# A change to a kernel

A Trainium2 kernel in raw Bass. Each change is traced through the code before it is run; then its result is given, and at the end why.

## The inputs

The reference program's inputs, by name, type and shape:

~~~text
L0_attn_inputs: float32 [2, 2048, 1024]
L0_attn_conv_w: float32 [3, 1024, 768]
L0_attn_conv_b: float32 [768]
L0_attn_wq: float32 [256, 16, 64]
L0_attn_bq: float32 [16, 64]
L0_attn_wk: float32 [256, 16, 64]
L0_attn_bk: float32 [16, 64]
L0_attn_wv: float32 [256, 16, 64]
L0_attn_bv: float32 [16, 64]
L0_attn_wo: float32 [16, 64, 256]
L0_attn_bo: float32 [256]
L0_attn_proj_w: float32 [256, 1024]
L0_attn_proj_b: float32 [1024]
L0_ffn_W_base: float32 [1024, 1024]
L0_ffn_b_base: float32 [1024]
L0_ffn_W_gate: float32 [8, 1024]
L0_ffn_W_thr: float32 [1, 1024]
L0_ffn_b_thr: float32 [1]
L0_ffn_A: float32 [8, 16, 1024]
L0_ffn_B: float32 [8, 1024, 16]
~~~

## The kernel

This version passes the check below. Parts that the changes do not touch are left out, as marked.

~~~python
from contextlib import ExitStack
import numpy as np
import concourse.bass as bass
from concourse import mybir
F32 = mybir.dt.float32
F32R = mybir.dt.float32r
ALU = mybir.AluOpType
ACT = mybir.ActivationFunctionType
AX_X = mybir.AxisListType.X
P = 128
BATCH, SEQ, DM = 2, 2048, 1024
TOK = BATCH * SEQ
TAPS = 3
WB = 256
HEADS, DH = 16, 64
# ... lines 16 to 18 left out
ST = 512
NST = TOK // ST
ST_SEQ = SEQ // ST
BLK = ST // P
NBLK = TOK // P
CC = DM // P
CF = 3 * WB // P
# ... lines 26 to 28 left out
XS = 4
WCOLS = DM + ER + EXPERTS + 2
GATE0 = DM + ER
BANKS = ((0, 512), (512, 896), (896, WCOLS))
SWEEPS = 2
UNITS = SWEEPS * NST
SF = CF // SWEEPS
PROD = TAPS + 1
# ... lines 37 to 42 left out
MAX_THRESHOLD, SCALING = 1.0 / 8.0, 2.0
HI, LO = 0, 1
PASSES = ((HI, HI), (HI, LO), (LO, HI))
class AttentionStart:
    V, Q, K = (4, 6), (0, 2), (2, 4)
    WV, WQ, WK, WO = range(4)
    NW = KC * HE
    def __init__(self, ctx, nc):
        def sb(name, shape, dt):
            return ctx.enter_context(nc.sbuf_tensor(name, shape, dt))
        def sem(name):
            return ctx.enter_context(nc.semaphore(name))
        NW, TILE = self.NW, CF * ST
        self.arena = sb("weights", [P, ARENA], F32R)
        self.stage = sb("weight_stage", [P, NW], F32)
        self.craw = sb("conv_tile", [P, CF, ST], F32)
        self.out = sb("features_out", [P, SF, ST], F32)
# ... lines 60 to 64 left out
        self.w = [self.arena[:, a:a + 2 * NW].rearrange("p (i n) -> p i n", i=2) for a in self.start]
        self.cs = self.arena[:, 6 * NW:6 * NW + 2 * TILE].rearrange("p (i f n) -> p i f n", i=2, f=CF)
        self.bias_loaded = sem("attn_bias_loaded")
        self.stage_loaded = sem("weight_stage_loaded")
        self.wq_loaded = sem("wq_loaded")
        self.w_hi, self.w_lo = sem("attn_w_hi"), sem("attn_w_lo")
# ... lines 71 to 74 left out
def conv_phase(nc, xT, conv_w, conv_b, convT, attn, attn_w, q_bias, k_bias, v_bias, o_bias):
    COLS = SF * P
    PAIRS = ST // 2
    LAST_UNIT = UNITS - 1
    with ExitStack() as ctx:
        def sb(name, shape, dt):
            return ctx.enter_context(nc.sbuf_tensor(name, shape, dt))
        def sem(name):
            return ctx.enter_context(nc.semaphore(name))
# ... lines 84 to 92 stand in the diff
        mid = sb("conv_mid", [P, SF, 2, PAIRS], F32)
        midmix = sb("conv_mid_mixed", [P, SF, 2, PAIRS], F32)
        out = attn.out
        bias = sb("conv_bias", [P, CF], F32)
        acc = [[ctx.enter_context(nc.psum_tensor(f"conv_acc{f}{i}", [P, 2, PAIRS], F32)) for i in range(2)]
# ... lines 98 to 104 stand in the diff
        x_used = sem("x_used")
        acc_done = sem("conv_acc_done")
        mid_ready, mid_mixed = sem("conv_mid_ready"), sem("conv_mid_mixed")
        out_ready = sem("conv_out_ready")
        stored = attn.stored
        def wait_free(eng, a, b):
            wait_used(eng, LAST_UNIT, (b - 1) * CC // ARENA)
        def wait_used(eng, u, c):
            if c == CC - 1:
                eng.wait_ge(acc_done, SF * (u + 1))
            else:
                eng.wait_ge(x_used, (CC - 1) * u + c + 1)
        def wait_slot(eng, u, c):
            if c >= XS:
                wait_used(eng, u, c - XS)
            elif not (isinstance(u, int) and u == 0):
                wait_used(eng, u - 1, c + CC - XS)
        block = ctx.enter_context(nc.Block())
        @block.sync
        def _(sp):
            def unit(t, sweep, u):
                for c in range(CC):
                    if c >= XS or not (isinstance(u, int) and u == 0):
                        sp.wait_ge(x_mix, CC * u + c - XS + 1)
                    sp.dma_start(xraw[:, c % XS, :, :], xT[t, c]).then_inc(x_loaded[c % XS], 16)
                    if sweep is not None:
                        n = CC * sweep + c
                        if n >= 2:
                            sp.wait_ge(w_lo, 2 * (n - 1))
                        sp.dma_start(wraw[:, n % 2, :, :], conv_w[sweep, c]).then_inc(w_loaded[n % 2], 16)
                    if c == CC - 1 and not (isinstance(u, int) and u == 0):
                        store(u - 1)
            def store(u):
                sp.wait_ge(out_ready, SF * u + SF)
                sp.dma_start(convT[u], out[:]).then_inc(stored, 16)
            sp.dma_start(bias[:], conv_b).then_inc(bias_loaded, 16)
            for sweep in range(SWEEPS):
                unit(0, sweep, NST * sweep)
                with sp.Fori(1, NST - 1) as t:
                    unit(t, None, NST * sweep + t)
                if sweep == SWEEPS - 1:
                    sp.dma_start(attn.stage[:], attn_w[attn.WV]).then_inc(attn.stage_loaded, 16)
                    sp.wait_ge(w_lo, 2 * SWEEPS * CC)
                    sp.dma_start(wq_raw, attn_w[attn.WQ]).then_inc(attn.wq_loaded, 16)
                    sp.wait_ge(stored, 16 * (NST + 1))
                    for i in range(SWEEPS):
                        sp.dma_start(attn.craw[:, i * SF:(i + 1) * SF, :], convT[i * NST]).then_inc(attn.c_loaded, 16)
                    for b, src in ((attn.bq, q_bias), (attn.bk, k_bias), (attn.bv, v_bias.partition_broadcast(P)),
                                   (attn.bo, o_bias)):
                        sp.dma_start(b[:], src).then_inc(attn.bias_loaded, 16)
                unit(NST - 1, None, NST * sweep + NST - 1)
            for n, before in ((attn.WK, attn.WV), (attn.WO, attn.WK)):
                sp.wait_ge(attn.w_lo, before + 1)
                sp.dma_start(attn.stage[:], attn_w[n]).then_inc(attn.stage_loaded, 16)
            store(LAST_UNIT)
        @block.gpsimd
        def _(pool):
# ... lines 162 to 174 stand in the diff
            nc.gpsimd.affine_select(out=attn.ident[:], in_=attn.ident[:], compare_op=ALU.not_equal, fill=1.0, base=0,
# ... lines 176 to 197 stand in the diff
                        act.wait_ge(mid_mixed, 2 * (SF * (u - 1) + f + 1))
                    nc.scalar.activation(mid[:, f, 0, :], acc[f][1][:, 0, :], ACT.Identity,
                                         bias=bias[:, SF * sweep + f:SF * sweep + f + 1]).then_inc(mid_ready, 1)
# ... lines 201 to 213 stand in the diff
                        split_attn(attn.WV, attn.stage[:], attn.stage_loaded, 16)
                    if c == CC - 1:
                        split_attn(attn.WQ, wq_raw, attn.wq_loaded, 16)
                        split_attn(attn.WK, attn.stage[:], attn.stage_loaded, 32)
                        act.wait_ge(attn.c_loaded, 16 * SWEEPS)
                        wait_free(act, attn.start[attn.WK], attn.start[attn.WO])
                        for a, b in (attn.V, attn.Q, attn.K):
                            nc.scalar.activation(attn.cs[:, HI, a:b, :], attn.craw[:, a:b, :], ACT.Copy).then_inc(attn.c_hi, 1)
            def split_attn(n, raw, loaded, count):
# ... lines 223 to 229 stand in the diff
                with act.Fori(NST * sweep + 2, NST * (sweep + 1) - 1) as u:
                    unit(u, None, sweep)
                unit(NST * (sweep + 1) - 1, None, sweep, sweep == SWEEPS - 1)
            copy_mid(LAST_UNIT, SWEEPS - 1)
        @block.vector
        def _(dve):
            def mix(u, c):
                even, odd, src = xraw[:, c % XS, 0, :], xraw[:, c % XS, 1, :], xraw[:, c % XS, :, :]
                dst = xmix[:, c % 2, :, :]
                if c >= 2 or not (isinstance(u, int) and u == 0):
                    dve.wait_ge(x_lo, CC * u + c - 1)
                dve.wait_ge(x_loaded[c % XS], 16 * (CC // XS * u + c // XS + 1))
                nc.vector.tensor_tensor(dst[:, 0:2, :], src[:, :, 0:PAIRS], src[:, :, 1:PAIRS + 1], ALU.subtract)
                nc.vector.tensor_tensor(dst[:, 2, :], odd[:, 0:PAIRS], even[:, 1:PAIRS + 1], ALU.add)
                nc.vector.tensor_tensor(dst[:, 3, :], even[:, 1:PAIRS + 1], odd[:, 0:PAIRS],
                                        ALU.subtract).then_inc(x_mix, 1)
            def split_x(u, c):
                dve.wait_ge(x_hi, CC * u + c + 1)
# ... lines 248 to 258 stand in the diff
                for f in range(SF):
                    count = SF * u + f + 1
                    dve.wait_ge(mid_ready, 2 * count)
                    nc.vector.tensor_tensor(midmix[:, f, 0, :], mid[:, f, 0, :], mid[:, f, 1, :],
                                            ALU.add).then_inc(mid_mixed, 1)
                    nc.vector.tensor_tensor(midmix[:, f, 1, :], mid[:, f, 0, :], mid[:, f, 1, :],
                                            ALU.subtract).then_inc(mid_mixed, 1)
                    dve.wait_ge(mid_mixed, 2 * count)
                    nc.vector.tensor_tensor(out[:, f, 0:ST:2], midmix[:, f, 0, :], acc[f][0][:, 0, :], ALU.add)
                    nc.vector.tensor_tensor(out[:, f, 1:ST:2], midmix[:, f, 1, :], acc[f][0][:, 1, :],
# ... lines 269 to 283 stand in the diff
                        split_attn(attn.WV, attn.stage[:])
                    if c == CC - 1:
                        split_attn(attn.WQ, wq_raw)
                        split_attn(attn.WK, attn.stage[:])
                        for n, (a, b) in enumerate((attn.V, attn.Q, attn.K)):
                            dve.wait_ge(attn.c_hi, n + 1)
                            nc.vector.tensor_tensor(attn.cs[:, LO, a:b, :], attn.craw[:, a:b, :],
                                                    attn.cs[:, HI, a:b, :].bitcast(F32), ALU.subtract).then_inc(attn.c_lo, 1)
            def split_attn(n, raw):
                dve.wait_ge(attn.w_hi, n + 1)
                nc.vector.tensor_tensor(attn.w[n][:, LO, :], raw, attn.w[n][:, HI, :].bitcast(F32),
                                        ALU.subtract).then_inc(attn.w_lo, 1)
            mix(0, 0)
            for sweep in range(SWEEPS):
                unit(NST * sweep, sweep)
                unit(NST * sweep + 1, None)
                with dve.Fori(NST * sweep + 2, NST * (sweep + 1) - 1) as u:
                    unit(u, None)
                unit(NST * (sweep + 1) - 1, None, sweep == SWEEPS - 1)
# ... lines 303 to 325 stand in the diff
                unit(NST * sweep, sweep)
                with pe.Fori(NST * sweep + 1, NST * (sweep + 1)) as u:
                    unit(u, None)
class FfnStart:
    EARLY = 2
    def __init__(self, ctx, nc, attn, proj_w, ffn_w, lora_b):
        def sb(name, shape, dt):
            return ctx.enter_context(nc.sbuf_tensor(name, shape, dt))
        def sem(name):
            return ctx.enter_context(nc.semaphore(name))
        def parts(a, n):
            return attn.arena[:, a:a + 2 * n].rearrange("p (i n) -> p i n", i=2)
        early = sb("ffn_weights", [P, self.EARLY, 2, WCOLS], F32R)
        wq = attn.start[attn.WQ]
        self.wp = [parts(attn.start[attn.WV] + 2 * DM * k, DM) for k in range(KC)]
# ... lines 341 to 346 stand in the diff
        self.B_NUMBER = self.EARLY
        self.weights = f[:self.EARLY] + [(lora_b, self.wb, DM)] + p + f[self.EARLY:]
        self.AFTER_V, self.AFTER_QK = self.EARLY + 1, self.EARLY + 1 + KC
        raw = attn.craw[:].rearrange("p f n -> p (f n)")
        self.xt = raw[:, 0:2 * DM].rearrange("p (i n) -> p i n", i=2)
        self.yr = raw[:, 2 * DM:2 * DM + 2 * KC * P].rearrange("p (i k n) -> p i k n", i=2, k=KC)
        self.ys = sb("y_split", [P, 2, 2, KC, P], F32R)
        self.pb = sb("proj_b_rows", [P, DM], F32)
        self.w_loaded = [sem(f"ffn_w_loaded{i}") for i in range(2)]
        self.w_hi, self.w_lo = sem("ffn_w_hi"), sem("ffn_w_lo")
# ... lines 357 to 362 left out
def attention_phase(nc, convT, attn, yT, ffn, x, y_blocks, proj_b):
    PAIRS = NST * HP
    with ExitStack() as ctx:
        def sb(name, shape, dt):
            return ctx.enter_context(nc.sbuf_tensor(name, shape, dt))
        def psum(name):
            return ctx.enter_context(nc.psum_tensor(name, [P, ST], F32))
        def sem(name):
            return ctx.enter_context(nc.semaphore(name))
# ... lines 372 to 391 left out
        def wo(part, s, cols):
            return w[attn.WO][:, part, :].rearrange("p (k n) -> p k n", k=HP)[:, s, cols]
        w_hi, w_lo = attn.w_hi, attn.w_lo
# ... lines 395 to 406 left out
        V, Q, K = attn.V, attn.Q, attn.K
        V_SPLIT, QK_SPLIT = 4, 5
        def pair(t, s):
            return HP * t + s
        def exists(t, s):
            return not isinstance(t, int) or 0 <= pair(t, s) < PAIRS
# ... lines 413 to 424 left out
        def _(sp):
            def load_conv(t):
                sp.wait_ge(c_lo, 3 * t)
                for sweep in range(2):
                    part = slice(sweep * CF // 2, (sweep + 1) * CF // 2)
# ... lines 430 to 458 left out
        def _(act):
# ... lines 460 to 465 left out
            def exp(g, s):
                for j in range(2):
                    act.wait_ge(ntop_ready, 2 * g + j + 1)
                    for i in range(j * BLK, (j + 1) * BLK):
                        last = nc.scalar.activation(probs[:, s % 2, i, :], probs[:, s % 2, i, :], ACT.Exp,
# ... lines 471 to 484 left out
            def split_ffn(n):
                _, dst, cols = ffn.weights[n]
# ... lines 487 to 491 left out
                nc.scalar.activation(dst[:, HI, :], ffn.stage[n % 2][:, 0:cols], ACT.Copy,
                                     scale=SCALING if n == ffn.B_NUMBER else 1.0).then_inc(ffn.w_hi, 1)
# ... lines 494 to 531 left out
        def _(dve):
# ... lines 533 to 543 left out
            def mask_max(g, s):
                for j in range(2):
                    dve.wait_ge(s_done, 2 * g + j + 1)
                    dve.sem_inc(scores_seen, 1)
                    heads = slice(j * BLK, (j + 1) * BLK)
                    for b in range(BLK):
                        i = j * BLK + b
                        last = nc.vector.tensor_tensor_reduce(
                            out=probs[:, s % 2, i, :], in0=ps_s[j][:, b * P:(b + 1) * P], in1=mask[:], scale=1.0,
                            scalar=LOWEST, op0=ALU.add, op1=ALU.max, accum_out=top[:, s % 2, i:i + 1])
                    last.then_inc(masked, 1)
                    dve.wait_ge(masked, 2 * g + j + 1)
                    nc.vector.tensor_scalar(ntop[:, s % 2, heads], top[:, s % 2, heads], -SCORE_SCALE, None,
                                            ALU.mult).then_inc(ntop_ready, 1)
            def normalize(g, s):
# ... lines 559 to 561 left out
                nc.vector.tensor_tensor(probs[:, s % 2, :, :], probs[:, s % 2, :, :],
                                        inv[:, s % 2, :].unsqueeze(2).broadcast_to([P, 2 * BLK, P]),
                                        ALU.mult).then_inc(normed, 1)
# ... lines 565 to 567 left out
            def heads_out(g, s):
                dve.wait_ge(o_hi, g + 1)
                nc.vector.tensor_tensor(oT[:, s % 2, LO, :], ps_o[:], oT[:, s % 2, HI, :].bitcast(F32),
                                        ALU.subtract).then_inc(o_lo, 1)
            def split_ffn(n):
                _, dst, cols = ffn.weights[n]
                raw, hi, lo = ffn.stage[n % 2][:, 0:cols], dst[:, HI, :].bitcast(F32), dst[:, LO, :]
                dve.wait_ge(ffn.w_hi, n + 1)
                if n == ffn.B_NUMBER:
                    nc.vector.scalar_tensor_tensor(out=lo, in0=raw, scalar=SCALING, in1=hi, op0=ALU.mult,
                                                   op1=ALU.subtract).then_inc(ffn.w_lo, 1)
                else:
                    nc.vector.tensor_tensor(lo, raw, hi, ALU.subtract).then_inc(ffn.w_lo, 1)
            def split_y():
                for i in range(2):
                    dve.wait_ge(ffn.y_hi, i + 1)
                    nc.vector.tensor_tensor(ffn.ys[:, i, LO, :, :], ffn.yr[:, i, :, :],
                                            ffn.ys[:, i, HI, :, :].bitcast(F32), ALU.subtract).then_inc(ffn.y_lo, 1)
            def tile(t):
                for s in range(HP):
                    normalize(pair(t, s), s)
                    if s == V_SPLIT and exists(t, HP):
# ... lines 590 to 599 stand in the diff
                    if exists(t, s - 1):
                        heads_out(pair(t, s - 1), s - 1)
                    if is_last(t):
                        for n in FFN_STEPS[s]:
# ... lines 604 to 606 left out
            dve.wait_ge(attn.bias_loaded, 64)
            v_out(0, 0, slice(0, ST))
            k_out(0, 0)
            v_out(1, 1, slice(0, ST))
            k_out(1, 1)
            dve.wait_ge(attn.masks, 2)
            mask_max(0, 0)
            for b in range(2, BLK):
                v_out(b, b, slice(0, ST))
            dve.wait_ge(w_hi, attn.WO + 1)
            nc.vector.tensor_tensor(w[attn.WO][:, LO, :], attn.stage[:], w[attn.WO][:, HI, :].bitcast(F32),
                                    ALU.subtract).then_inc(w_lo, 1)
# ... lines 619 to 622 left out
        def _(pe):
            def project_v(n, b, cols):
# ... lines 625 to 627 left out
                for kc in range(KC):
                    for a, c in PASSES:
                        last = nc.tensor.matmul(ps_v[:], cs[:, a, V[0] + kc, b * P:(b + 1) * P], wqkv(attn.WV, c, kc, cols),
# ... lines 631 to 633 left out
            def project_qk(g, s, copied=None, count=0):
                for n, (weight, part, out) in enumerate(((attn.WQ, Q, ps_qt), (attn.WK, K, ps_kt))):
# ... lines 636 to 638 left out
                    for kc in range(KC):
                        for a, c in PASSES:
                            last = nc.tensor.matmul(out[:], wqkv(weight, a, kc, slice(s * P, (s + 1) * P)),
# ... lines 642 to 644 left out
            def make_scores(g, s, first):
# ... lines 646 to 649 left out
                for j in range(2):
                    rows = slice(j * DH, (j + 1) * DH)
                    for b in range(BLK):
                        cols = slice(b * P, (b + 1) * P)
                        last = nc.tensor.matmul(ps_s[j][:, cols], qT[rows, s % 2, cols], kT[rows, s % 2, cols],
                                                start=True, stop=True)
                    last.then_inc(s_done, 1)
            def transpose_probs(g, s, projected):
# ... lines 658 to 660 left out
                for j, out in enumerate((ps_qt, ps_kt)):
                    for b in range(BLK):
                        last = nc.tensor.transpose(out[:, b * P:(b + 1) * P], probs[:, s % 2, j * BLK + b, :], ident[:])
                    last.then_inc(t_done, 1)
            def weigh_v(g, s, groups, first):
# ... lines 666 to 670 left out
                for j in range(2):
                    head = slice((2 * s + j) * DH, (2 * s + j + 1) * DH)
                    for b in range(BLK):
                        cols = slice(b * P, (b + 1) * P)
                        last = nc.tensor.matmul(ps_o[j * DH:(j + 1) * DH, cols], v[:, b, head], probsT[:, j, cols],
                                                start=True, stop=True)
                last.then_inc(o_done, 1)
            def add_out(t, g, s, first):
# ... lines 679 to 681 left out
                for m in range(KC):
                    for i, (a, c) in enumerate(PASSES):
                        last = nc.tensor.matmul(ps_y[m][:], wo(a, s, slice(m * P, (m + 1) * P)), oT[:, s % 2, c, :],
# ... lines 685 to 710 left out
            pe.wait_ge(w_lo, attn.WK + 1)
            pe.wait_ge(c_lo, 3)
            project_v(0, 0, slice(0, ST))
            project_qk(0, 0)
            project_v(1, 1, slice(0, ST))
            project_qk(1, 1, (q_ready, k_ready), 1)
            make_scores(0, 0, True)
            for b in range(2, BLK):
                project_v(b, b, slice(0, ST))
            pe.wait_ge(attn.masks, 2)
            tiles(pe, tile)
            weigh_v(PAIRS - 1, HP - 1, pair(NST, 0), False)
            for g in (PAIRS - 2, PAIRS - 1):
                add_out(NST - 1, g, g % HP, False)
def ffn_phase(nc, x, yT, ffn, b_base, b_thr, out):
    with ExitStack() as ctx:
        def sb(name, shape, dt):
            return ctx.enter_context(nc.sbuf_tensor(name, shape, dt))
        def psum(name):
            return ctx.enter_context(nc.psum_tensor(name, [P, ST], F32))
        def sem(name):
            return ctx.enter_context(nc.semaphore(name))
        wp, wf, wb = ffn.wp, ffn.wf, ffn.wb
        pb, bb = ffn.pb, sb("base_b_rows", [P, DM], F32)
        bt = sb("thr_b", [P, 2], F32)
        ident = sb("identity2", [P, P], F32)
# ... lines 737 to 743 stand in the diff
        mv = sb("ln_mean_var", [P, 2, 2], F32)
        var_eps, rstd = sb("ln_var_eps", [P, 2], F32), sb("ln_rstd", [P, 2], F32)
        minus_half, eps = sb("minus_half", [P, 1], F32), sb("eps", [P, 1], F32)
        hg = sb("h_and_gate", [P, LAST - P], F32)
# ... lines 748 to 753 left out
        wsum = sb("gate_sum", [P, 3], F32)
        hw = sb("h_weighted", [P, ER], F32)
        hT = sb("h_weighted_T", [P, 2, P], F32R)
        ps_a = [psum("ps_a0"), psum("ps_a1")]
        ps_f = [[psum(f"ps_f{i}{n}") for n in range(3)] for i in range(2)]
        HT0 = LAST
        bias_loaded, bt_ready = sem("ffn_bias_loaded"), sem("thr_b_negated")
# ... lines 761 to 764 left out
        res1_ready, res2_ready = sem("res1_ready"), sem("res2_ready")
        ln1_step, ln2_step = sem("ln1_step"), sem("ln2_step")
# ... lines 767 to 769 left out
        x1_ready, x1b_ready = sem("x1_ready"), sem("x1b_ready")
        xT_done, xT_hi, xT_lo = sem("x1T_done"), sem("x1T_hi"), sem("x1T_lo")
        gate_done = sem("gate_done")
        base_done = sem("moe_done")
# ... lines 774 to 777 left out
        out_ready = sem("out_ready")
        stored = [sem(f"out_stored{i}") for i in range(2)]
        block = ctx.enter_context(nc.Block())
        LN_STEPS, GATE_STEPS = 3, 7
# ... lines 782 to 789 left out
        def last(n, d):
            return n is not None and n + d >= NBLK
# ... lines 792 to 815 left out
        def _(pool):
# ... lines 817 to 830 left out
            def window(i, par, n):
# ... lines 832 to 837 left out
                if not last(n, 1):
# ... lines 839 to 843 left out
            nc.gpsimd.affine_select(out=ident[:], in_=ident[:], compare_op=ALU.not_equal, fill=1.0, base=0,
                                    pattern=[[-1, P]], channel_multiplier=1).then_inc(id_ready, 1)
            inverse_root(0, 0)
            pool.wait_ge(bias_loaded, 32)
            add_base_b(0, 0, False)
            windows(pool, window)
            inverse_root(NBLK - 1, 1)
        @block.scalar
        def _(act):
            def split_y(i, par):
                act.wait_ge(y_loaded[par], 8 * (i - par) + 16)
                act.wait_ge(proj_done, 2 * (i - 1))
                nc.scalar.activation(ys[:, par, HI, :, :], yr[:, par, :, :], ACT.Copy).then_inc(y_hi, 1)
            def gate_exps(i):
                act.wait_ge(ngm_ready, i + 1)
                nc.scalar.activation(ge[:], hg[:, ER:ER + EXPERTS], ACT.Exp, bias=ngm[:, 0:1],
                                     accum_out=den[:, 0:1]).then_inc(ge_ready, 1)
                nc.scalar.activation(den[:, 1:2], hg[:, ER + EXPERTS:ER + EXPERTS + 1], ACT.Exp, scale=-1.0,
                                     bias=bt[:, 1:2]).then_inc(ge_ready, 1)
# ... lines 863 to 909 stand in the diff
                    b = min(b, DM)
# ... lines 911 to 919 stand in the diff
                                        ALU.subtract).then_inc(y_lo, 1)
            def gate(i, par):
                base = GATE_STEPS * i
                dve.wait_ge(gate_done, i + 1)
                nc.vector.tensor_copy(hg[:], ps_f[par][2][:, P:LAST]).then_inc(hg_ready, 1)
# ... lines 925 to 927 left out
                nc.vector.tensor_scalar(den[:, 1:2], den[:, 1:2], 1.0, 1.0 / MAX_THRESHOLD, ALU.add,
                                        ALU.mult).then_inc(gate_step, 1)
                dve.wait_ge(gate_step, base + 1)
                nc.vector.reciprocal(inv[:], den[:]).then_inc(gate_step, 1)
                dve.wait_ge(gate_step, base + 2)
                nc.vector.tensor_scalar(adapted[:], ge[:], inv[:, 0:1], inv[:, 1:2], ALU.mult,
                                        ALU.subtract).then_inc(gate_step, 1)
                dve.wait_ge(gate_step, base + 3)
                nc.vector.tensor_scalar(wts[:], adapted[:], 0.0, None, ALU.max).then_inc(gate_step, 1)
                dve.wait_ge(gate_step, base + 4)
                nc.vector.tensor_reduce(wsum[:, 0:1], wts[:], AX_X, ALU.add).then_inc(gate_step, 1)
                dve.wait_ge(gate_step, base + 5)
                nc.vector.scalar_tensor_tensor(out=wsum[:, 1:2], in0=wsum[:, 0:1], scalar=0.0, in1=wsum[:, 0:1],
                                               op0=ALU.is_equal, op1=ALU.add).then_inc(gate_step, 1)
                dve.wait_ge(gate_step, base + 6)
                nc.vector.reciprocal(wsum[:, 2:3], wsum[:, 1:2]).then_inc(gate_step, 1)
                dve.wait_ge(gate_step, base + 7)
                nc.vector.scalar_tensor_tensor(
                    out=hw[:].rearrange("p (e r) -> p e r", e=EXPERTS),
                    in0=hg[:, 0:ER].rearrange("p (e r) -> p e r", e=EXPERTS), scalar=wsum[:, 2:3],
                    in1=wts[:].unsqueeze(2).broadcast_to([P, EXPERTS, RANK]),
                    op0=ALU.mult, op1=ALU.mult).then_inc(hw_ready, 1)
            def split_hT(i, par):
# ... lines 951 to 988 stand in the diff
            def transpose_x1(i, par):
                pe.wait_ge(x1_ready, i + 1)
                for h in range(2):
                    for c in range(4):
# ... lines 993 to 1011 stand in the diff
                                 stop=True, skip_group_check=True).then_inc(hT_done, 1)
            def experts(i, par):
                pe.wait_ge(hT_lo, i + 1)
                for n, (a0, b0) in enumerate(BANKS):
                    b0 = min(b0, DM)
                    for k, (a, b) in enumerate(PASSES):
                        mm = nc.tensor.matmul(ps_f[par][n][:, 0:b0 - a0], hT[:, a, :], wb[:, b, a0:b0],
# ... lines 1019 to 1036 stand in the diff
    yT = nc.dram_tensor("yT_scratch", [P, KC, TOK], F32).ap()
    with ExitStack() as ctx:
        attn = AttentionStart(ctx, nc)
        conv_phase(nc, ins["xT"], ins["conv_w"], ins["conv_b"], convT, attn, ins["attn_w"], ins["q_bias"],
                   ins["k_bias"], ins["v_bias"], ins["o_bias"])
        ffn = FfnStart(ctx, nc, attn, ins["proj_w"], ins["ffn_w"], ins["lora_b"])
        attention_phase(nc, convT, attn, TileColumns(yT, ST), ffn, ins["x"], TileColumns(yT, P), ins["proj_b"])
# ... lines 1044 to 1049 left out
def kernel(**inputs):
# ... lines 1051 to 1054 left out
    padded = np.zeros((BATCH, DM, SEQ + TAPS - 1), x.dtype)
    padded[:, :, 1:SEQ + 1] = x.transpose(0, 2, 1)
    xT = np.stack([padded[t // ST_SEQ, :, (t % ST_SEQ) * ST:(t % ST_SEQ) * ST + WIN] for t in range(NST)])
# ... lines 1058 to 1089 left out
~~~

## The check

Each version is built for the chip and then run in the instruction-level simulator with its race detector on. The run must end, and the outputs must be finite and agree with the reference within bounds. A version can fail by a data race, a semaphore race, a deadlock, NaN or inf, wrong values, a read of memory that it has not written, or a refusal by the build. The simulator fills memory that was never written with NaN and refuses most reads of bytes that still belong to an earlier tile. The race detector takes semaphore waits and drains, with what follows from them, as order. Queue order serves between TensorE's matmuls and transposes, except in the row-tile case below; on another engine it does not order a compute instruction's write after an earlier compute instruction's read, whatever the distance. It also counts as data races, when nothing orders them, two engines on one PSUM bank and 32-partition quadrant, reads included; two matmuls from different row tiles of one tiling mode into one bank and quadrant; and two Pool instructions in which different Q7 cores both read or both write the same 16 partitions, the cores being counted from each operand's start partition. A wait on an engine's compute instruction covers its earlier compute instructions. Most reads of SBUF or PSUM bytes last written under another tensor's name are refused, padding included.

## Change 1, to the kernel above

~~~diff
--- before.py
+++ after.py
@@ -84,9 +84,8 @@
         w = attn.arena[:].rearrange("p (c i k n) -> p c i k n", c=CC, i=2, k=PROD)
         wraw = sb("conv_w_raw", [P, 2, TAPS, COLS], F32)
         wq_raw = wraw[:].rearrange("p i k n -> p (i k n)")[:, 0:attn.NW]
-        whalf = sb("conv_w_half", [P, TAPS, COLS], F32)
         wsum = sb("conv_w_sum", [P, COLS], F32)
-        wmix = sb("conv_w_mixed", [P, 2, COLS], F32)
+        wmix = sb("conv_w_mixed", [P, 2, 2, COLS], F32)
         xraw = sb("x_raw", [P, XS, 2, PAIRS + 1], F32)
         xmix = sb("x_mixed", [P, 2, PROD, PAIRS], F32)
         xs = sb("x_split", [P, XS, 2, PROD, PAIRS], F32R)
@@ -98,7 +97,7 @@
                for f in range(SF)]
         bias_loaded = sem("conv_bias_loaded")
         w_loaded = [sem(f"conv_w_loaded{i}") for i in range(2)]
-        w_half, w_sum, w_mix = sem("conv_w_halved"), sem("conv_w_summed"), sem("conv_w_mixed")
+        w_sum, w_mix = sem("conv_w_summed"), sem("conv_w_mixed")
         w_hi, w_lo = sem("conv_w_hi"), sem("conv_w_lo")
         x_loaded = [sem(f"x_loaded{i}") for i in range(XS)]
         x_mix, x_hi, x_lo = sem("x_mixed"), sem("x_hi"), sem("x_lo")
@@ -162,13 +161,16 @@
             nc.gpsimd.memset(attn.mask[:], 0.0).then_inc(attn.zeroed, 1)
             nc.gpsimd.memset(attn.ident[:], 0.0).then_inc(attn.zeroed, 1)
             for n in range(SWEEPS * CC):
-                pool.wait_ge(w_half, n + 1)
-                nc.gpsimd.tensor_tensor(wsum[:], whalf[:, 0, :], whalf[:, 2, :], ALU.add).then_inc(w_sum, 1)
+                raw, mix = wraw[:, n % 2, :, :], wmix[:, n % 2, :, :]
+                pool.wait_ge(w_loaded[n % 2], 16 * (n // 2 + 1))
+                if n > 0:
+                    pool.wait_ge(w_mix, 2 * n)
+                nc.gpsimd.tensor_tensor(wsum[:], raw[:, 0, :], raw[:, 2, :], ALU.add).then_inc(w_sum, 1)
                 pool.wait_ge(w_sum, n + 1)
-                if n > 0:
-                    pool.wait_ge(w_lo, 2 * n)
-                nc.gpsimd.tensor_tensor(wmix[:, 0, :], wsum[:], whalf[:, 1, :], ALU.add).then_inc(w_mix, 1)
-                nc.gpsimd.tensor_tensor(wmix[:, 1, :], wsum[:], whalf[:, 1, :], ALU.subtract).then_inc(w_mix, 1)
+                if n > 1:
+                    pool.wait_ge(w_lo, 2 * (n - 1))
+                nc.gpsimd.tensor_tensor(mix[:, 0, :], wsum[:], raw[:, 1, :], ALU.add).then_inc(w_mix, 1)
+                nc.gpsimd.tensor_tensor(mix[:, 1, :], wsum[:], raw[:, 1, :], ALU.subtract).then_inc(w_mix, 1)
             pool.wait_ge(attn.zeroed, 2)
             nc.gpsimd.affine_select(out=attn.mask[:], in_=attn.mask[:], compare_op=ALU.is_ge, fill=MASKED, base=0,
                                     pattern=[[-1, P]], channel_multiplier=1).then_inc(attn.masks, 1)
@@ -176,22 +178,22 @@
                                     pattern=[[-1, P]], channel_multiplier=1).then_inc(attn.masks, 1)
         @block.scalar
         def _(act):
-            def halve_weights(n):
-                act.wait_ge(w_loaded[n % 2], 16 * (n // 2 + 1))
-                if n > 0:
-                    act.wait_ge(w_mix, 2 * n)
-                nc.scalar.activation(whalf[:], wraw[:, n % 2, :, :], ACT.Copy, scale=0.5).then_inc(w_half, 1)
-            def split_weights(n, c):
+            def split_weights(n, c, i):
                 if n >= CC:
                     wait_used(act, NST - 1, c)
-                nc.scalar.activation(w[:, c, HI, 0:2, :], wraw[:, n % 2, 0:TAPS:2, :], ACT.Copy).then_inc(w_hi, 1)
-                act.wait_ge(w_mix, 2 * n + 2)
-                nc.scalar.activation(w[:, c, HI, 2:4, :], wmix[:], ACT.Copy).then_inc(w_hi, 1)
+                if i == 0:
+                    act.wait_ge(w_loaded[n % 2], 16 * (n // 2 + 1))
+                    nc.scalar.activation(w[:, c, HI, 0:2, :], wraw[:, n % 2, 0:TAPS:2, :], ACT.Copy).then_inc(w_hi, 1)
+                else:
+                    act.wait_ge(w_mix, 2 * n + 2)
+                    nc.scalar.activation(w[:, c, HI, 2:4, :], wmix[:, n % 2, :, :], ACT.Copy, scale=0.5).then_inc(w_hi, 1)
             def split_x(u, c):
                 act.wait_ge(x_mix, CC * u + c + 1)
                 wait_slot(act, u, c)
                 nc.scalar.activation(xs[:, c % XS, HI, :, :], xmix[:, c % 2, :, :], ACT.Copy).then_inc(x_hi, 1)
             def copy_mid(u, sweep):
+                if isinstance(u, int) and u == 0:
+                    act.wait_ge(bias_loaded, 16)
                 for f in range(SF):
                     act.wait_ge(acc_done, SF * u + f + 1)
                     if not (isinstance(u, int) and u == 0):
@@ -201,13 +203,12 @@
                     nc.scalar.activation(mid[:, f, 1, :], acc[f][1][:, 1, :], ACT.Copy).then_inc(mid_ready, 1)
             def unit(u, sweep, before, last=False):
                 for c in range(CC):
-                    if sweep is not None:
-                        halve_weights(CC * sweep + c)
                     split_x(u, c)
-                    if sweep is not None:
-                        split_weights(CC * sweep + c, c)
                     if c == 2 and before is not None:
                         copy_mid(u - 1, before)
+                    if sweep is not None:
+                        for i in range(2):
+                            split_weights(CC * sweep + c, c, i)
                     if not last:
                         continue
                     if c == CC - 2:
@@ -223,7 +224,6 @@
                 act.wait_ge(loaded, count)
                 wait_free(act, attn.start[n], attn.start[n] + 2 * attn.NW)
                 nc.scalar.activation(attn.w[n][:, HI, :], raw, ACT.Copy).then_inc(attn.w_hi, 1)
-            act.wait_ge(bias_loaded, 16)
             for sweep in range(SWEEPS):
                 unit(NST * sweep, sweep, sweep - 1 if sweep else None)
                 unit(NST * sweep + 1, None, sweep)
@@ -248,11 +248,13 @@
                 nc.vector.tensor_tensor(xs[:, c % XS, LO, :, :], xmix[:, c % 2, :, :],
                                         xs[:, c % XS, HI, :, :].bitcast(F32), ALU.subtract).then_inc(x_lo, 1)
             def split_weights(n, c):
-                for i, raw in enumerate((wraw[:, n % 2, 0:TAPS:2, :], wmix[:])):
-                    part = slice(2 * i, 2 * i + 2)
-                    dve.wait_ge(w_hi, 2 * n + i + 1)
-                    nc.vector.tensor_tensor(w[:, c, LO, part, :], raw, w[:, c, HI, part, :].bitcast(F32),
-                                            ALU.subtract).then_inc(w_lo, 1)
+                dve.wait_ge(w_hi, 2 * n + 1)
+                nc.vector.tensor_tensor(w[:, c, LO, 0:2, :], wraw[:, n % 2, 0:TAPS:2, :],
+                                        w[:, c, HI, 0:2, :].bitcast(F32), ALU.subtract).then_inc(w_lo, 1)
+                dve.wait_ge(w_hi, 2 * n + 2)
+                nc.vector.scalar_tensor_tensor(out=w[:, c, LO, 2:4, :], in0=wmix[:, n % 2, :, :], scalar=0.5,
+                                               in1=w[:, c, HI, 2:4, :].bitcast(F32), op0=ALU.mult,
+                                               op1=ALU.subtract).then_inc(w_lo, 1)
             def finish(u):
                 if not (isinstance(u, int) and u == 0):
                     dve.wait_ge(stored, 16 * u)
@@ -269,15 +271,21 @@
                                             ALU.subtract).then_inc(out_ready, 1)
             def unit(u, sweep, last=False):
                 for c in range(CC):
+                    first = isinstance(u, int) and u == 0 and c == 0
+                    if first:
+                        split_x(u, c)
+                        split_weights(c, c)
                     if c < CC - 1:
                         mix(u, c + 1)
                     elif not last:
                         mix(u + 1, 0)
+                    if first:
+                        continue
                     split_x(u, c)
+                    if c == 2 and not (isinstance(u, int) and u == 0):
+                        finish(u - 1)
                     if sweep is not None:
                         split_weights(CC * sweep + c, c)
-                    if c == 2 and not (isinstance(u, int) and u == 0):
-                        finish(u - 1)
                     if not last:
                         continue
                     if c == CC - 2:
@@ -303,23 +311,28 @@
             finish(LAST_UNIT)
         @block.tensor
         def _(pe):
+            def products(u, c, f, ks):
+                for k in ks:
+                    for i, (a, b) in enumerate(PASSES):
+                        last = nc.tensor.matmul(acc[f][k // 2][:, k % 2, :], w[:, c, a, k, f * P:(f + 1) * P],
+                                                xs[:, c % XS, b, k, :], start=(c == 0 and k % 2 == 0 and i == 0),
+                                                stop=(c == CC - 1 and k % 2 == 1 and i == 2), skip_group_check=True)
+                if c == CC - 1 and PROD - 1 in ks:
+                    last.then_inc(acc_done, 1)
+                return last
             def unit(u, sweep):
                 for c in range(CC):
                     if sweep is not None:
-                        pe.wait_ge(w_lo, 2 * (CC * sweep + c + 1))
+                        pe.wait_ge(w_lo, 2 * (CC * sweep + c) + 1)
                     pe.wait_ge(x_lo, CC * u + c + 1)
                     for f in range(SF):
                         if c == 0 and not (isinstance(u, int) and u == 0):
                             pe.wait_ge(out_ready, SF * (u - 1) + f + 1)
-                        for k in range(PROD):
-                            for i, (a, b) in enumerate(PASSES):
-                                last = nc.tensor.matmul(acc[f][k // 2][:, k % 2, :], w[:, c, a, k, f * P:(f + 1) * P],
-                                                        xs[:, c % XS, b, k, :],
-                                                        start=(c == 0 and k % 2 == 0 and i == 0),
-                                                        stop=(c == CC - 1 and k % 2 == 1 and i == 2),
-                                                        skip_group_check=True)
-                        if c == CC - 1:
-                            last.then_inc(acc_done, 1)
+                        last = products(u, c, f, range(PROD) if sweep is None else (0, 1))
+                    if sweep is not None:
+                        pe.wait_ge(w_lo, 2 * (CC * sweep + c) + 2)
+                        for f in range(SF):
+                            last = products(u, c, f, (2, 3))
                     if c < CC - 1:
                         last.then_inc(x_used, 1)
             for sweep in range(SWEEPS):
@@ -341,6 +354,8 @@
         self.wf = [early[:, k, :, :] for k in range(self.EARLY)]
         self.wf += [parts(wq + 2 * WCOLS * k, WCOLS) for k in range(CC - self.EARLY)]
         self.wb = parts(attn.start[attn.WO] + 2 * attn.NW, DM)
+        wo = attn.start[attn.WO]
+        self.x1T = attn.arena[:, wo:wo + 4 * DM].rearrange("p (i h k n) -> p i h k n", i=2, h=2, k=CC)
         self.stage = [attn.stage, sb("weight_stage1", [P, WCOLS], F32)]
         f = [(ffn_w[k], self.wf[k], WCOLS) for k in range(CC)]
         p = [(proj_w[k], self.wp[k], DM) for k in range(KC)]
@@ -590,10 +605,10 @@
                         split(t + 1, [(0, V)])
                     if exists(t, s + 2):
                         k_out(pair(t, s + 2), (s + 2) % HP)
+                    if exists(t, s + 1):
+                        mask_max(pair(t, s + 1), s + 1)
                     if s == QK_SPLIT and exists(t, HP):
                         split(t + 1, [(1, Q), (2, K)])
-                    if exists(t, s + 1):
-                        mask_max(pair(t, s + 1), s + 1)
                     probsT_out(pair(t, s))
                     if s < BLK or exists(t, HP):
                         v_out(*v_group(t, s))
@@ -737,7 +752,7 @@
         xt, yr, ys = ffn.xt, ffn.yr, ffn.ys
         x1 = sb("x1", [P, 2, DM], F32)
         x1b = sb("x1_plus_bias", [P, 2, DM], F32)
-        x1T = sb("x1_T", [P, 2, CC, P], F32R)
+        x1T = ffn.x1T
         res = sb("residual_sum", [P, 2, DM], F32)
         ot = sb("out_tile", [P, 2, DM], F32)
         stats = sb("ln_stats", [P, 2, 2, 6], F32)
@@ -863,47 +878,50 @@
             def split_hT(i, par):
                 act.wait_ge(hT_done, i + 1)
                 nc.scalar.activation(hT[:, HI, :], ps_f[par][2][:, HT0:HT0 + P], ACT.Copy).then_inc(hT_hi, 1)
-            def split_xT(i):
+            def split_xT(i, par):
                 for h in range(2):
                     act.wait_ge(xT_done, 2 * i + h + 1)
-                    nc.scalar.activation(x1T[:, HI, 4 * h:4 * h + 4, :], ps_a[h][:], ACT.Copy).then_inc(xT_hi, 1)
+                    nc.scalar.activation(x1T[:, par, HI, 4 * h:4 * h + 4, :], ps_a[h][:], ACT.Copy).then_inc(xT_hi, 1)
             def window(i, par, n):
                 if not last(n, 2):
                     split_y(i + 2, par)
                 gate_exps(i)
+                if not last(n, 1):
+                    split_xT(i + 1, 1 - par)
                 split_hT(i, par)
-                if not last(n, 1):
-                    split_xT(i + 1)
             act.wait_ge(bias_loaded, 32)
             nc.scalar.mul(bt[:, 1:2], bt[:, 0:1], -1.0).then_inc(bt_ready, 1)
             act.wait_ge(bt_ready, 1)
-            split_xT(0)
+            split_xT(0, 0)
             windows(act, window)
         @block.vector
         def _(dve):
-            def layernorm(i, k, src, dst, step, ready):
-                base = LN_STEPS * i
+            def ln_stats(i, k, src, step):
                 for h in range(2):
                     nc.vector.bn_stats(stats[:, k, h, :], src[:, h * ST:(h + 1) * ST]).then_inc(step, 1)
-                dve.wait_ge(step, base + 2)
+                dve.wait_ge(step, LN_STEPS * i + 2)
                 dve.sem_inc(stats_seen, 1)
                 nc.vector.bn_aggr(mv[:, k, :], stats[:, k, :, :]).then_inc(step, 1)
-                dve.wait_ge(step, base + 3)
+            def ln_apply(i, k, src, dst, step, ready):
+                dve.wait_ge(step, LN_STEPS * i + 3)
                 dve.wait_ge(rstd_ready[k], i + 1)
                 nc.vector.tensor_scalar(dst, src, mv[:, k, 0:1], rstd[:, k:k + 1], ALU.subtract,
                                         ALU.mult).then_inc(ready, 1)
-            def first_norm(i, par, reuse):
+            def first_norm(i, par, reuse, banks=ps_a):
                 dve.wait_ge(xb_ready, i + 1)
                 for h in range(2):
                     dve.wait_ge(proj_done, 2 * i + h + 1)
                     cols = slice(h * ST, (h + 1) * ST)
-                    nc.vector.tensor_tensor(res[:, 0, cols], ps_a[h][:], xt[:, par, cols], ALU.add).then_inc(res1_ready, 1)
+                    nc.vector.tensor_tensor(res[:, 0, cols], banks[h][:], xt[:, par, cols], ALU.add).then_inc(res1_ready, 1)
                 dve.wait_ge(res1_ready, 2 * i + 2)
                 if reuse:
                     dve.wait_ge(xT_done, 2 * i - 2)
                     dve.wait_ge(x1b_ready, i - 1)
-                layernorm(i, 0, res[:, 0, :], x1[:, par, :], ln1_step, x1_ready)
-            def second_norm(i, par, reuse):
+                ln_stats(i, 0, res[:, 0, :], ln1_step)
+                ln_apply(i, 0, res[:, 0, :], x1[:, par, :], ln1_step, x1_ready)
+            def second_sum(i, par):
+                if not (isinstance(i, int) and i == 0):
+                    dve.wait_ge(out_ready, i)
                 dve.wait_ge(x1b_ready, i + 1)
                 dve.wait_ge(base_done, i + 1)
                 for n, (a, b) in enumerate(BANKS):
@@ -911,9 +929,11 @@
                     nc.vector.tensor_tensor(res[:, 1, a:b], ps_f[par][n][:, 0:b - a], x1b[:, par, a:b],
                                             ALU.add).then_inc(res2_ready, 1)
                 dve.wait_ge(res2_ready, 3 * i + 3)
+                ln_stats(i, 1, res[:, 1, :], ln2_step)
+            def second_norm(i, par, reuse):
                 if reuse:
                     dve.wait_ge(stored[par], 8 * (i - par))
-                layernorm(i, 1, res[:, 1, :], ot[:, par, :], ln2_step, out_ready)
+                ln_apply(i, 1, res[:, 1, :], ot[:, par, :], ln2_step, out_ready)
             def split_y(i, par):
                 dve.wait_ge(y_hi, i + 1)
                 nc.vector.tensor_tensor(ys[:, par, LO, :, :], yr[:, par, :, :], ys[:, par, HI, :, :].bitcast(F32),
@@ -951,38 +971,41 @@
                 dve.wait_ge(hT_hi, i + 1)
                 nc.vector.tensor_tensor(hT[:, LO, :], ps_f[par][2][:, HT0:HT0 + P], hT[:, HI, :].bitcast(F32),
                                         ALU.subtract).then_inc(hT_lo, 1)
-            def split_xT(i):
+            def split_xT(i, par):
                 for h in range(2):
                     dve.wait_ge(xT_hi, 2 * i + h + 1)
                     part = slice(4 * h, 4 * h + 4)
-                    nc.vector.tensor_tensor(x1T[:, LO, part, :], ps_a[h][:].rearrange("p (c n) -> p c n", c=4),
-                                            x1T[:, HI, part, :].bitcast(F32), ALU.subtract).then_inc(xT_lo, 1)
+                    nc.vector.tensor_tensor(x1T[:, par, LO, part, :], ps_a[h][:].rearrange("p (c n) -> p c n", c=4),
+                                            x1T[:, par, HI, part, :].bitcast(F32), ALU.subtract).then_inc(xT_lo, 1)
             def window(i, par, n):
                 if not last(n, 1):
-                    first_norm(i + 1, 1 - par, n != 0)
+                    first_norm(i + 1, 1 - par, n != 0, ps_f[1] if n == 0 else ps_a)
                 if not last(n, 2):
                     split_y(i + 2, par)
                 gate(i, par)
                 if n != 0:
+                    second_sum(i - 1, 1 - par)
+                if not last(n, 1):
+                    split_xT(i + 1, 1 - par)
+                split_hT(i, par)
+                if n != 0:
                     second_norm(i - 1, 1 - par, n is None or n >= 3)
-                split_hT(i, par)
-                if not last(n, 1):
-                    split_xT(i + 1)
             first_norm(0, 0, False)
-            split_xT(0)
+            split_xT(0, 0)
             windows(dve, window)
+            second_sum(NBLK - 1, 1)
             second_norm(NBLK - 1, 1, True)
         @block.tensor
         def _(pe):
-            def project(i, par, first):
+            def project(i, par, banks=ps_a):
                 pe.wait_ge(y_lo, i + 1)
-                if not first:
+                if not (isinstance(i, int) and i < 2):
                     pe.wait_ge(xT_lo, 2 * i)
                 for h in range(2):
                     n = 0
                     for kc in range(KC):
                         for a, b in PASSES:
-                            mm = nc.tensor.matmul(ps_a[h][:], ys[:, par, a, kc, :], wp[kc][:, b, h * ST:(h + 1) * ST],
+                            mm = nc.tensor.matmul(banks[h][:], ys[:, par, a, kc, :], wp[kc][:, b, h * ST:(h + 1) * ST],
                                                   start=(n == 0), stop=(n == 5))
                             n += 1
                     mm.then_inc(proj_done, 1)
@@ -993,19 +1016,15 @@
                         mm = nc.tensor.transpose(ps_a[h][:, c * P:(c + 1) * P],
                                                  x1[:, par, (4 * h + c) * P:(4 * h + c + 1) * P], ident[:])
                     mm.then_inc(xT_done, 1)
-            def base(i, par, reuse):
-                pe.wait_ge(xT_lo, 2 * i + 2)
-                if reuse:
-                    pe.wait_ge(res2_ready, 3 * (i - 1))
-                for n in (2, 0, 1):
-                    a0, b0 = BANKS[n]
-                    for kc in range(CC):
-                        for k, (a, b) in enumerate(PASSES):
-                            mm = nc.tensor.matmul(ps_f[par][n][:, 0:b0 - a0], x1T[:, a, kc, :], wf[kc][:, b, a0:b0],
-                                                  start=(kc == 0 and k == 0), stop=(n == 2 and kc == CC - 1 and k == 2),
-                                                  skip_group_check=True)
-                    if n == 2:
-                        mm.then_inc(gate_done, 1)
+            def base(i, par, n, kcs):
+                a0, b0 = BANKS[n]
+                for kc in kcs:
+                    for k, (a, b) in enumerate(PASSES):
+                        mm = nc.tensor.matmul(ps_f[par][n][:, 0:b0 - a0], x1T[:, par, a, kc, :], wf[kc][:, b, a0:b0],
+                                              start=(kc == 0 and k == 0), stop=(n == 2 and kc == CC - 1 and k == 2),
+                                              skip_group_check=True)
+                if n == 2:
+                    mm.then_inc(gate_done, 1)
             def transpose_h(i, par):
                 pe.wait_ge(hw_ready, i + 1)
                 nc.tensor.matmul(ps_f[par][2][:, HT0:HT0 + P], hw[:], ident[:], is_transpose=True, start=False,
@@ -1019,18 +1038,24 @@
                                               start=False, stop=(k == 2), skip_group_check=True)
                 mm.then_inc(base_done, 1)
             def window(i, par, n):
-                base(i, par, n is None or n >= 2)
-                transpose_h(i, par)
+                pe.wait_ge(xT_lo, 2 * i + 2)
+                if n is None or n >= 2:
+                    pe.wait_ge(res2_ready, 3 * (i - 1))
+                base(i, par, 2, range(CC))
+                base(i, par, 0, range(CC))
                 if not last(n, 1):
                     transpose_x1(i + 1, 1 - par)
+                base(i, par, 1, range(CC // 2))
+                transpose_h(i, par)
+                base(i, par, 1, range(CC // 2, CC))
                 experts(i, par)
                 if not last(n, 2):
-                    project(i + 2, par, False)
+                    project(i + 2, par)
             pe.wait_ge(ffn.w_lo, len(ffn.weights))
-            project(0, 0, True)
+            project(0, 0)
+            project(1, 1, ps_f[1])
             pe.wait_ge(id_ready, 1)
             transpose_x1(0, 0)
-            project(1, 1, False)
             windows(pe, window)
 def build(nc, ins, out):
     convT = nc.dram_tensor("convT_scratch", [2 * NST, P, CF // 2, ST], F32).ap()
~~~

### Trace

1. The hunks in order.
- `whalf` and `w_half` go. `wmix` becomes [P,2,2,COLS], with slot n % 2.
- Pool reads `wraw` directly, with new waits on `w_loaded`, `w_mix` and `w_lo`.
- Act: `split_weights(n, c, i)` applies scale 0.5 on the second half and runs after `copy_mid`. The `bias_loaded` wait moves into `copy_mid(0)`.
- DVE: the mixed LO part uses `scalar_tensor_tensor`. The first unit is reordered, and `finish` precedes `split_weights`.
- PE conv: `products` covers k in (0,1), then (2,3).
- `x1T` moves into the arena at `start[WO]` with two slots.
- Attention: `mask_max` runs before the Q/K split.
- FFN: `layernorm` is cut in two, `second_sum` is new, `project(1)` goes to `ps_f[1]`, and the PE, Act and DVE windows are reordered.

2. Is `wraw` reloaded under Pool? SP loads n after `w_lo >= 2*(n-1)`. That is the second LO split of n-2, which waits `w_hi` 2(n-2)+2, whose Act instruction waited `w_mix` 2(n-2)+2. Both Pool mixes of n-2 are therefore complete. `wq_raw` waits `w_lo` 32, after all 16 chunks. The same chain keeps load n+2 from filling `w_loaded[n % 2]` before both waiters of load n pass.

3. `wsum` and `wmix`. Pool at n=1 waits `w_mix` 2, so both readers of the old `wsum` are done. At n=2 it waits `w_lo` 2, so Act and DVE are finished with slot 0; at n=15 it waits 28, covering n=13. The read of `wsum` follows `w_sum` n+1. Values: before, 0.5a+0.5c±0.5b; now HI = round(0.5·mix) and LO = 0.5·mix − HI. Raw taps 0 and 2 were never halved. The new operands are all SBUF with shape [P,2,384], legal on DVE. Space falls by 4608 − 3072 bytes.

4. Bias. The first `copy_mid` is `unit(1, None, 0)`, giving `copy_mid(0, 0)` with integer 0, so the wait is emitted before the first bias read and covers later Act reads.

5. First trips. DVE runs mix(0,0), split_x(0,0), split_weights(0,0), mix(0,1), then continues. Act runs split_x(0,0) and both weight halves without needing mix(0,1). SP issues chunk 1 freely; weight 2 waits `w_lo` 2. Chunk c=1 on DVE has no circular need: x load 2 comes after weight load 1, which has no wait.

6. Sweep boundary, u=8. PE at c=0 waits `out_ready` 22, from finish(7), run by DVE at c=2. Could something before it need PE unit 8? Act split_x(8,0..2) waits unit 7 chunks 4 to 6, and weights 8 and 9 wait unit 7 chunks 0 and 1. Pool n=9 waits `w_lo` 16, from DVE c=0. finish(7) waits stored 112, from store(6), issued in SP unit 7. No cycle.

7. PE halves. PE waits `w_lo` 2n+1 for k=0,1 and 2n+2 for k=2,3, matching the written parts. `acc[f][0]` and `acc[f][1]` are separate 2 KiB banks; `start` stays at c=0, k even, i=0, so k=1 or 3 overwrites cleared columns, as the Trainium skill's PSUM page describes for `first_mm`. All three `out_ready` waits precede the second f loop. `acc_done` is attached to k=3 only, SF times; `x_used` is on the final matmul of the chunk. Act reads bank (f,1) after f's last product while PE is in other banks.

8. Attention at s=5. `mask_max` for pair (t,6) now precedes split(t+1,Q,K). Its scores use projections of tile t, and `k_out` just before is pair (t,7), also tile t. The Q/K parts of tile t+1 are first needed for pair (t+1,0), whose `k_out` comes at s=6. The body of `split` and the PE step order are left out; the printed lines show no need for the later split.

9. `x1T` place. It is 4·DM = 4096 elements, 2·2·8·128. NW = KC·HE, with KC = CF's two chunks per role and HE = 16·64, is 2048, so W_O spans 4096 and `wb` begins at `start[WO] + 2*NW`, directly after. `start` is left out, but cs begins at 6·NW = 12288 and ends at 18432; W_O there ends at 22528, and `wb` ends at 24576, the arena of 8·2·4·384. `wf` already lies below W_O on that layout. W_O's last readers are earlier PE matmuls; Act writes `x1T` only after `xT_done`, a later PE instruction, which covers them. The arena name is unchanged, and each slot is written before it is read.

10. `x1T` slots. Act split_xT(i+1) writes slot 1-par while PE still reads slot par in base bank 1. The older reader of 1-par, base(i-1), precedes transpose_x1(i+1) on PE, so `xT_done` covers it. DVE writes LO after `xT_hi`. PE base(i) waits `xT_lo` 2i+2.

11. `ps_a` and `ps_f[1]` at the start. project(0) fills `ps_a`; project(1) fills `ps_f[1][0]` and `[1]`; its inputs come from `split_y`'s two trips in attention. transpose_x1(0) waits `x1_ready` 1, after DVE read `ps_a`. Window 0 waits `xT_lo` 2, then transpose_x1(1) waits `x1_ready` 2, so first_norm(1) has read `ps_f[1]` before window 1's base overwrites it. project(2) waits `xT_lo` 4.

12. Does project(1), now ahead of transpose_x1(0), lose the order protecting `res[:, 0]`? first_norm(1) writes it after ln_apply(0) read it, and `proj_done` 3 no longer implies `x1_ready` 1. However, DVE runs `split_xT(0, 0)` between them, waiting `xT_hi` 1, then Act's `xT_done` 1, then PE's `x1_ready` 1. This closes it. Later project(i+1) follows transpose_x1(i) on PE.

13. `res[:, 1]`, `mv`, `rstd`. second_sum(i) waits `out_ready` i, completion of ln_apply(i-1), which had waited `rstd_ready[1]`, so Pool's read of `mv` is also done. Pool rewrites `rstd` only with statistics from after that wait. For i=31 it needs 31, given by second_norm(30) in window 31. Index 0 skips the wait and is an integer at n=1.

14. Window i for deadlock. PE: base 2, base 0, transposes (i+1), half base 1, transpose_h, rest, experts, project. DVE: first_norm(i+1) needs project(i+1) from window i-1; the gate needs base 2; second_sum(i-1) needs experts(i-1); split_xT needs the transposes; split_hT needs transpose_h, after `hw_ready`. Act has gate_exps, split_xT, split_hT in the same order. `res2_ready` 3(i-1) comes from DVE window i-1. Pool and SP window bodies are left out; `second_norm` still follows first_norm and split_y of the same window.

15. Banks in the window. The `hg` copy reads bank 2 of par while PE writes banks 0 and 1 and `ps_a`. Experts writes bank 2 after `hT_lo`. second_sum reads the other par set, rewritten only after `res2_ready`. Bank 1's two halves start only at kc=0, and nothing else enters that bank.

16. No printed fault was found. The riskiest new access is the `res[:, 0]` rewrite in first_norm(1), closed by `dve.wait_ge(xT_hi, 2 * i + h + 1)`; next is the `res[:, 1]` rewrite, closed by `dve.wait_ge(out_ready, i)`. The remaining doubt lies in the hidden Pool and SP windows and the attention step. The forecast is a pass.

Verdict before the run: it passes the check (chance of passing: 86 in 100).

### Result

The version passed the check.

## Why change 1 passed

A near version failed with a data race:

~~~text
RaceCondition: Single-core race (core 0)
WRITE(residual_sum) without proper synchronization with prior op READ(residual_sum) which is DVE instruction #3168, but this WRITE is only synchronized with DVE instructions through #3167.
[cut]
~~~

From that version to this one:

~~~diff
--- before.py
+++ after.py
@@ -921,4 +921,6 @@
                 ln_apply(i, 0, res[:, 0, :], x1[:, par, :], ln1_step, x1_ready)
             def second_sum(i, par):
+                if not (isinstance(i, int) and i == 0):
+                    dve.wait_ge(out_ready, i)
                 dve.wait_ge(x1b_ready, i + 1)
                 dve.wait_ge(base_done, i + 1)
~~~

The easiest place to break is `res[:, 1, :]` at the tail. `ln_apply` of block i-1 reads it, and `second_sum` of block i writes it again. The check states the rule: outside TensorE, queue order does not order a compute instruction's write after an earlier compute instruction's read.

`second_norm(i - 1, ...)` is now the last DVE work in a window. In a middle window, later waits cover its read anyway: `dve.wait_ge(res1_ready, 2 * i + 2)` and the `gate_step` waits are met by DVE instructions issued after it.

After the last window, `second_sum(NBLK - 1, 1)` follows `second_norm(30)` at once. Without the new line it waits only for `x1b_ready` 32 and `base_done` 32. `base_done` 32 follows `hT_lo` 32, from `split_hT(31)`, which is issued just before that `ln_apply`.

The near message fits: the read is DVE #3168 and the write is ordered only through #3167. Likely these are `ln_apply(30)` and `split_hT(31)`; the message names only the buffer and ids. `dve.wait_ge(out_ready, i)`, here 31, waits for the `ln_apply` itself. In the passing kernel before the change, `split_hT(31)` came after `second_norm(30)`, so `base_done` 32 covered the read. What the near version would do on a chip is not run.

The trace in hindsight. Step 13 decided it: it tied the rewrite of `res[:, 1]` to `out_ready` i and gave 31 for i=31. It did not say that only the tail needs the line, and step 16 ranked that rewrite second.

Step 6 is false in "Pool n=9 waits `w_lo` 16, from DVE c=0": 16 is reached by chunk 7, in unit 0 at c=7; c=0 of unit 8 brings 18. Step 15 is false in "nothing else enters that bank": `experts` also writes bank 1 of its set, after both halves, and `project(1, 1, ps_f[1])` writes `ps_f[1][1]` before the windows.

Steps 8, 9 and 14 rested partly on left-out lines. The pass settles their doubts for the simulator: the attention order, the arena layout, and the Pool and SP windows.

To carry over. When a DVE read is moved to the end of a loop body, check the first rewrite after the loop: the waits of the next trip no longer stand between them, and a wait on another engine may cover only the DVE instruction before the read.
